# A change to a kernel

A Trainium2 kernel in Tile. Each change is traced through the code before it is run; then its result is given, and at the end why.

## The inputs

From the reference program:

~~~python
kernel_name = 'mk_gnn_preln_d1_gnn_r8_3d1fe4'
_drawn_inputs = setup_inputs
def setup_inputs(seed: int=0):
    np.random.seed(seed)
    _w = jnp.asarray
    def _rec_inputs():
        import jax
        import jax.numpy as jnp
        _gk = jax.random.key(seed)
        x = -0.0002117 + 1 * jax.random.normal(jax.random.fold_in(_gk, 1), (12500, 256), jnp.float32)
        src = jax.random.randint(jax.random.fold_in(_gk, 2), (200000,), 0, 12500, jnp.int32)
        dst = jax.random.randint(jax.random.fold_in(_gk, 3), (200000,), 0, 12500, jnp.int32)
        _o = jnp.argsort(dst, stable=True)
        src = src[_o]
        dst = dst[_o]
        return (x, src, dst)
    x, src, dst = _rec_inputs()
    def _L0_gnn_setup():
        import jax, jax.numpy as jnp
        import numpy as np
        N = 12500
        D = 256
        E = 37500
        BN_EPS = 1e-05
        def _batchnorm(x, gamma, beta):
            mean = jnp.mean(x, axis=0)
            var = jnp.var(x, axis=0)
            return (x - mean) * jax.lax.rsqrt(var + BN_EPS) * gamma + beta
        key = jax.random.key(seed)
        ks = jax.random.split(key, 8)
        h = jax.random.normal(ks[0], (N, D), dtype=jnp.float32)
        edge_index = jax.random.randint(ks[1], (2, E), 0, N, dtype=jnp.int64)
        W1 = jax.random.normal(ks[2], (D, 2 * D), dtype=jnp.float32) / np.sqrt(D)
        b1 = jnp.zeros((2 * D,), dtype=jnp.float32)
        g1 = jnp.ones((2 * D,), dtype=jnp.float32)
        bt1 = jnp.zeros((2 * D,), dtype=jnp.float32)
        W2 = jax.random.normal(ks[3], (2 * D, D), dtype=jnp.float32) / np.sqrt(2 * D)
        b2 = jnp.zeros((D,), dtype=jnp.float32)
        g2 = jnp.ones((D,), dtype=jnp.float32)
        bt2 = jnp.zeros((D,), dtype=jnp.float32)
        eps_gin = jnp.zeros((), dtype=jnp.float32)
        return {'h': h, 'edge_index': edge_index, 'W1': W1, 'b1': b1, 'g1': g1, 'bt1': bt1, 'W2': W2, 'b2': b2, 'g2': g2, 'bt2': bt2, 'eps_gin': eps_gin}
    _L0_gnn_all = _L0_gnn_setup()
    _L0_gnn_in = {k: v for k, v in _L0_gnn_all.items() if k in ('W1', 'b1', 'g1', 'bt1', 'W2', 'b2', 'g2', 'bt2', 'eps_gin')}
    del _L0_gnn_all
    return {'x': x, 'src': src, 'dst': dst, 'L0_gnn_W1': _L0_gnn_in['W1'], 'L0_gnn_b1': _L0_gnn_in['b1'], 'L0_gnn_g1': _L0_gnn_in['g1'], 'L0_gnn_bt1': _L0_gnn_in['bt1'], 'L0_gnn_W2': _L0_gnn_in['W2'], 'L0_gnn_b2': _L0_gnn_in['b2'], 'L0_gnn_g2': _L0_gnn_in['g2'], 'L0_gnn_bt2': _L0_gnn_in['bt2'], 'L0_gnn_eps_gin': _L0_gnn_in['eps_gin']}
def setup_inputs(seed=0):
    import zlib
    import numpy as np
    out = dict(_drawn_inputs(seed))
    spreads = {'L0_gnn_b1': (0.0, 0.8),
     'L0_gnn_g1': (1.0, 0.2),
     'L0_gnn_bt1': (0.0, 0.302),
     'L0_gnn_b2': (0.0, 0.8),
     'L0_gnn_g2': (1.0, 0.2),
     'L0_gnn_bt2': (0.0, 0.1)}
    factors = {}
    for name, (base, spread) in spreads.items():
        noise = np.random.default_rng([zlib.crc32(name.encode()), seed]).standard_normal(out[name].shape)
        drawn = base * np.exp(spread * noise) if base else spread * noise
        out[name] = jnp.asarray(drawn.astype(out[name].dtype))
    for name, factor in factors.items():
        out[name] = (out[name] * factor).astype(out[name].dtype)
    return out
~~~

## The kernel

This version passes the check below. Parts that the changes do not touch are left out, as marked.

~~~python
import functools
from contextlib import ExitStack
import concourse.bass as bass
import concourse.tile as tile
from concourse import mybir
# ... lines 6 to 11 stand in the diff
PSUM = bass.MemoryType.PSUM
DRAM = bass.MemoryType.DRAM
# ... lines 14 to 28 stand in the diff
CLOSE = 5
@with_exitstack
def kernel_body(
# ... lines 32 to 46 left out
):
    nc = tc.nc
    N, D = x.shape
    E = src.shape[0]
    H = w1.shape[1]
    DC = D // P
    HC = H // P
    CH = P * R
    NCH = -(-N // CH)
    assert N % R == 0 and E // P >= LEAD * GT
    chunks = []
    for g in range(NCH):
        rows = min(CH, N - g * CH)
        chunks.append((g * CH, rows // R))
    NTILE = -(-E // P)
    full_tiles = E // P
    left = E - full_tiles * P
# ... lines 64 to 69 stand in the diff
    consts = ctx.enter_context(tc.tile_pool(name="consts", bufs=1))
    dram = ctx.enter_context(tc.tile_pool(name="dram", bufs=1, space=DRAM))
    h_tab = dram.tile([N, 2 * D], F32, name="h_tab")
    h_one = dram.tile([N, D], F32, name="h_one")
    def move(eng, sb, table, g, store):
        n0, w = chunks[g]
# ... lines 76 to 85 left out
    nc.gpsimd.iota(jp, pattern=[[1, P]], base=0, channel_multiplier=-1)
    ident = consts.tile([P, P], F32, name="ident")
# ... lines 88 to 92 left out
    srcT = consts.tile([P, NBLK * P], I32, name="srcT")
    dstT = consts.tile([P, NBLK * P], F32, name="dstT")
    shift = consts.tile([P, NG], F32, name="shift")
    base = consts.tile([P, NG], F32, name="base")
    flag = consts.tile([1, 1], I32, name="flag")
    col_i = consts.tile([P, WIDE], I32, name="col_i")
    row_i = consts.tile([P, 1], I32, name="row_i")
# ... lines 100 to 106 stand in the diff
    def slots(ga, t, n=1):
        for lo, hi, tile_ in ga:
            if lo <= t < hi:
                assert t + n <= hi
                return tile_[:, t - lo : t - lo + n, :]
# ... lines 112 to 129 left out
    at = 0
    for _, n in vec_list:
# ... lines 132 to 134 left out
    with ExitStack() as es:
        raw = es.enter_context(tc.tile_pool(name="raw", bufs=1))
        ps_t = es.enter_context(tc.tile_pool(name="ps_t", bufs=3, space=PSUM))
        ps_v = es.enter_context(tc.tile_pool(name="ps_v", bufs=1, space=PSUM))
        PART = NBLK * P
        whole = E // PART
# ... lines 141 to 154 left out
        at = 0
# ... lines 156 to 193 left out
        first = raw.tile([P, P], F32, name="first")
        nc.gpsimd.memset(first, 0.0)
        nc.gpsimd.memset(first[0:1, :], 1.0)
        pb = ps_v.tile([P, NG], F32, name="pb")
        nc.tensor.matmul(
# ... lines 199 to 204 stand in the diff
        nc.gpsimd.iota(row_i, pattern=[[0, 1]], base=0, channel_multiplier=1)
        for i in range(EARLY):
            for t in reversed(range(GT)):
                k = i * GT + t
                nc.gpsimd.indirect_dma_start(
                    out=slot(early[i], t), out_offset=None, in_=x,
                    in_offset=bass.IndirectOffsetOnAxis(ap=srcF if k == GT - 1 else srcE[:, k : k + 1], axis=0),
                )
        nc.vector.tensor_sub(shift, pb, place)
# ... lines 214 to 229 stand in the diff
            nc.scalar.activation(
                below[:rows, :n], v[:rows, t0 : t0 + n], AF.Relu, bias=zero[:rows], scale=-1.0,
                accum_out=cnt[:rows, 2 * k : 2 * k + 1],
            )
            nc.vector.reduce_max(top[:rows, k : k + 1], v[:rows, t0 : t0 + n], axis=mybir.AxisListType.X)
            nc.vector.tensor_scalar(
# ... lines 236 to 244 stand in the diff
        nc.vector.tensor_scalar(flag, some, 1.0, None, op0=OP.min)
        nc.scalar.copy(vcols, pv)
    st1 = consts.tile([P, HC, NCH, 6], F32, name="st1")
# ... lines 248 to 250 left out
    def merge(st, mv, count, upto):
# ... lines 252 to 254 left out
        both = st[:, :, upto - 1, :].rearrange("p f (k s) -> p f k s", s=3)
# ... lines 256 to 260 left out
    def norm(pool, st, mv, count, gamma, beta, bias, tag, upto=1):
# ... lines 262 to 264 left out
        of = pool.tile([P, count], F32, name="of" + tag)
# ... lines 266 to 276 left out
        sc, of, sd, mean = (t[:, f : f + 1] for t in to)
# ... lines 278 to 294 left out
        nb = ln.tile([P, R], F32, name="nb")
# ... lines 296 to 302 left out
    def fast():
        parts = []
        for n0, w in chunks:
            n = w * R
            parts.append([(c, min(P, n - c * P)) for c in range(-(-n // P))])
        def pieces(g):
            whole = sum(rows == P for _, rows in parts[g])
# ... lines 310 to 312 left out
        def carry(eng, sb, table, g, store):
            n0 = chunks[g][0]
# ... lines 315 to 322 left out
        with ExitStack() as fs:
            keep = fs.enter_context(tc.tile_pool(name="keep", bufs=1))
            norm1 = [keep.tile([P, HC], F32, name=name) for name in ("sc1", "of1", "sd1", "mean1")]
            sc1, of1 = norm1[:2]
            four_of = lambda t, at: t[:, at : at + R, :].rearrange("p a b -> p (a b)").rearrange(
                "p (d n) -> p d n", d=DC
            )
            pair0 = [four_of(lands[k][1], 0) for k in range(EARLY)] + [four_of(lands[1][0], at) for at in (0, R)]
            h_cols = dram.tile([NCH, P, DC, CH], F32, name="h_cols")
            t_tab = dram.tile([NCH, P, HC, CH], F32, name="t_tab")
            with ExitStack() as es:
# ... lines 334 to 354 stand in the diff
                nc.vector.tensor_copy(col, col_i)
                row = keep.tile([P, 1], F32, name="row")
# ... lines 357 to 362 stand in the diff
                    st = sel.tile([P, n, 3], F32, name="st" + tag, bufs=3)
                    waited = tag == "g" and wait_for(k, nc.vector)
# ... lines 365 to 379 left out
                def scale(tag, k):
# ... lines 381 to 384 left out
                    nb = sel.tile([P, n], F32, name="nb" + tag, bufs=3)
# ... lines 386 to 413 left out
                def h_halves(g):
# ... lines 415 to 419 left out
                    carry(nc.sync, both_place.rearrange("p c k d -> p c (k d)"), h_tab, g, store=True)
                def turn(g):
# ... lines 422 to 428 stand in the diff
                            )
                        pcs[g].append(ph)
# ... lines 431 to 439 left out
                groups = [(t0, min(GT, NTILE - t0)) for t0 in range(0, NTILE, GT)]
                gathered = {i: early[i] for i in range(EARLY)}
                landing = [tc.alloc_semaphore(f"whole{k}") for k in range(AHEAD + 1 + RING)]
# ... lines 443 to 449 stand in the diff
                    if i >= LEAD:
                        pair = rows_pool.tile([P, 2 * GT, D], F32, name="gt")
                        ga = ((0, GT, pair.rearrange("p (t k) d -> p t (k d)", k=2)),)
                    elif k < EARLY:
                        ga = early[k]
                    else:
                        ga = ((0, GT, singles[k - EARLY]),)
                    for t in reversed(range(t0, t0 + n)):
                        rows = left if t == full_tiles else P
                        fetch = nc.gpsimd.indirect_dma_start(
                            out=slot(ga, t - t0)[:rows], out_offset=None, in_=x if i < LEAD else h_tab,
                            in_offset=bass.IndirectOffsetOnAxis(ap=srcT[:rows, t : t + 1], axis=0),
                        )
                        if i < NG - 2:
                            tc.no_tile_sem_insts.add(fetch.ins.name)
                            tc.add_to_no_dep_group(f"rows{i}", fetch.ins)
                            fetch.then_inc(inside if t > t0 else landing[place_of(i)], 16)
                    if i < NG - 2:
                        uses[place_of(i)] += 1
                        arrival[i] = landing[place_of(i)], 16 * uses[place_of(i)]
                    gathered[i] = ga
                def wait_for(i, eng):
                    if i in arrival:
                        eng.wait_ge(*arrival.pop(i))
                        return True
                def behind(i, reader):
                    tc.declare_no_dep(reader.ins, group=f"rows{i}", reason="its engine waits for the group's semaphore")
# ... lines 477 to 481 left out
                def reach(i):
                    lo, hi = span(i)
                    return range(max(lo, 0) // CH, -(-min(hi, N) // CH))
                zc, ohs, summed, zss, ats, placed, slices = {}, {}, {}, {}, {}, {}, {}
                def z_load(c):
                    n = chunks[c][1] * R
                    zc[c] = zcp.tile([P, DC, CH], F32, name="zc")
                    nc.sync.dma_start(zc[c][:, :, :n], h_cols[c, :, :, :n])
                def z_scale(c):
                    n = chunks[c][1] * R
# ... lines 492 to 498 stand in the diff
                        col[:, :P].unsqueeze(1).to_broadcast([P, n, P]),
                        dstT[:, t0 : t0 + n].unsqueeze(2).to_broadcast([P, n, P]),
                        op=OP.is_equal,
                    )
                halves = []
                def sum_place(i):
                    if i >= LEAD:
                        return ps_s.tile([P, 2, D], F32, name="ps")
                    if not halves:
                        pair = ps_s.tile([P, 2, D], F32, name="ps")
                        halves.extend((pair[:, 1, :], pair[:, 0, :]))
                    return halves.pop()
                def sums(i, among=()):
                    t0, n = groups[i]
                    ga, oh = gathered.pop(i), ohs.pop(i)
# ... lines 514 to 516 left out
                    at = {(k + 1) * n // (len(among) + 1): work for k, work in enumerate(among)}
                    for k, j in enumerate(order):
                        if k in at:
                            at[k]()
                        rows = left if t0 + j == full_tiles else P
# ... lines 522 to 529 left out
                def edges_at(i):
                    t0, n = groups[i]
                    w = width(i)
                    off = sel.tile([P, 1], F32, name="off")
                    nc.vector.tensor_sub(off, shift[:, i : i + 1], row)
                    to = sel.tile([P, GT], F32, name="to")
                    nc.vector.tensor_scalar(to[:, :n], dstT[:, t0 : t0 + n], off, None, op0=OP.add)
                    ohs[i] = []
# ... lines 538 to 544 stand in the diff
                            col[:, :w].unsqueeze(1).to_broadcast([P, m, w]),
                            to[:, k : k + m].unsqueeze(2).to_broadcast([P, m, w]),
                            op=OP.is_equal,
                        )
                        ohs[i] += [oh[:, j, :] for j in range(m)]
                def sums_at(i, among=()):
                    t0, n = groups[i]
                    ga, oh, w = gathered.pop(i), ohs.pop(i), width(i)
                    if i < NG - 1:
                        pz = [ps_s.tile([P, 2, D], F32, name="ps")[:, 0, :] for _ in range(DC)]
                    else:
                        pz = [ps_z.tile([P, DC, WIDE], F32, name="pz2")[:, 0, :] for _ in range(DC)]
                    at = {k * n // (len(among) + 1): work for k, work in enumerate(among, 1)}
                    for j in reversed(range(n)):
                        if n - 1 - j in at:
                            at[n - 1 - j]()
                        rows = left if t0 + j == full_tiles else P
# ... lines 562 to 566 left out
                                    rhs=oh[j][:rows].bitcast(F32R),
                                    start=(j == n - 1 and k == 0), stop=(j == 0 and k == 1),
                                )
# ... lines 570 to 575 stand in the diff
                            zss[i], ps.rearrange("p k d -> p d k"), axis=mybir.AxisListType.X, op=OP.add
                        )
                    else:
                        copy(zss[i], ps)
                def spots(i):
                    ats[i] = sel.tile([P, WIDE], F32, name="at", bufs=3)
                    n = width(i)
                    nc.vector.tensor_scalar(ats[i][:, :n], col[:, :n], shift[:, i : i + 1], None, op0=OP.is_equal)
                def put(i):
# ... lines 585 to 599 stand in the diff
                            for d in range(DC):
                                nc.vector.tensor_add(side[:, d, :], pz[d][:, a - lo : b - lo], side[:, d, :])
                            continue
                        nc.vector.tensor_add(side, pz[:, :, a - lo : b - lo], side)
                def slice_of(c, f):
                    n = chunks[c][1] * R
# ... lines 606 to 612 stand in the diff
                            rhs=zc[c][:, d, :n], start=(d == 0), stop=(d == DC - 1),
                        )
                    slices[c, f] = ph
                    if f == HC - 1:
                        del zc[c]
                def take(c, f, copy=nc.scalar.copy):
# ... lines 619 to 625 stand in the diff
                    copy(ts[:, :n], ph[:, :n])
                    eng.dma_start(t_tab[c, :, f, :n], ts[:, :n])
                def finish(c):
# ... lines 629 to 634 left out
                        relu_of(pair0[f // DC], f)
                    for part in (2, 3):
                        for k in range(DC):
# ... lines 638 to 647 stand in the diff
                    gather(i)
                for i in range(FRONT):
                    edges(i)
                for k in range(2):
                    look(gathered[k], GT // 2, "g", k)
                    root("g", k)
                scale("g", 0)
                relus(gathered[0], GT, gathered[0], "g", 0)
# ... lines 656 to 677 stand in the diff
                    if i + 1 < LEAD:
                        relus(gathered[i + 1], GT, gathered[i + 1], "g", i + 1)
                    if i < NCH:
# ... lines 681 to 695 left out
                        h_halves(i)
                    for c in scales.get(i, ()):
                        z_scale(c)
# ... lines 699 to 705 stand in the diff
                    queue = queue[1:]
                    def slice_ups():
                        for c, f in taken:
                            slice_of(c, f)
# ... lines 710 to 721 stand in the diff
                        gather(i + AHEAD)
                    if i == DIRECT - 1:
                        for part, place in enumerate(pair0):
                            nc.sync.dma_start(place, t_tab[part // 2, :, part % 2 * DC : part % 2 * DC + DC, :])
                    if i < DIRECT:
                        spots(i)
                    if i + FRONT < DIRECT:
# ... lines 729 to 736 stand in the diff
                        merge(st1, mv1, HC, NCH - 1)
                    while near < i:
                        if near < DIRECT:
# ... lines 740 to 743 left out
                        if near < DIRECT:
                            put(near)
                        near += 1
# ... lines 747 to 753 stand in the diff
                        slice_of(c, f)
                        take(c, f)
                    ready = [functools.partial(slice_and_take, c, f) for c, f in queue if c < NCH - 1]
# ... lines 757 to 765 left out
                    queue = []
                assert added == near == NG and whole == NCH and not zc, list(zc)
            tin = fs.enter_context(tc.tile_pool(name="tin", bufs=1, reuse_waits="tile"))
            ax, az, by, bv = ([], [], [], [])
            for k in range(2):
                for side, name in ((ax, "ax"), (az, "az"), (by, "by"), (bv, "bv")):
                    side.append(tin.tile([P, DC, CH], F32, name=f"{name}{k}"))
            ax.append(tin.tile([P, DC, CH], F32, name="ax2"))
# ... lines 774 to 779 left out
            late = fs.enter_context(tc.tile_pool(name="late", bufs=1, reuse_waits="tile"))
# ... lines 781 to 784 left out
            xin = fs.enter_context(tc.tile_pool(name="xin", bufs=XIN, reuse_waits="tile"))
# ... lines 786 to 798 left out
            with tc.tile_pool(name="ps_y", bufs=2, space=PSUM, reuse_waits="tile") as ps_y:
# ... lines 800 to 987 left out
            with tc.tile_pool(name="ps_o", bufs=4, space=PSUM, reuse_waits="tile") as ps_o:
# ... lines 989 to 1031 left out
    def general():
        NT = -(-(N + P + 1) // P) * P
        agg = [dram.tile([NT, D], F32, name=f"agg{k}") for k in range(COPIES)]
        with ExitStack() as gs_:
            keep = gs_.enter_context(tc.tile_pool(name="gkeep", bufs=1))
# ... lines 1037 to 1040 left out
            spare = keep.tile([P, 1], F32, name="spare")
# ... lines 1042 to 1049 left out
            with tc.tile_pool(name="gln", bufs=3) as ln, tc.tile_pool(name="zer", bufs=1) as zp:
# ... lines 1051 to 1074 left out
            with ExitStack() as es:
                ps_row = es.enter_context(tc.tile_pool(name="ps_row", bufs=2, space=PSUM))
# ... lines 1077 to 1079 left out
                acc = es.enter_context(tc.tile_pool(name="acc", bufs=4))
# ... lines 1081 to 1083 left out
                def gather(i):
                    t0, n = groups[i]
                    gs = []
                    for t in range(t0, t0 + n):
                        gt = gat.tile([P, D], F32, name="ggt")
                        nc.gpsimd.indirect_dma_start(
                            out=gt, out_offset=None, in_=h_one,
                            in_offset=bass.IndirectOffsetOnAxis(ap=srcT[:, t : t + 1], axis=0),
                        )
                        gs.append(gt)
                    gathered[i] = gs
                def add_up(i):
                    q, n = groups[i]
                    row = ps_row.tile([P, GROUP, P], F32, name="row")
# ... lines 1098 to 1101 left out
                    same = sel.tile([P, GROUP, P], F32, name="same")
# ... lines 1103 to 1108 left out
                    shift = sel.tile([P, GROUP], F32, name="shift")
# ... lines 1110 to 1222 left out
                    ot = ysb.tile([P, R, D], F32, name="got")
                    nc.vector.tensor_add(ot[:w], po[:w], xt[:w])
                    move(nc.scalar, ot, out, g, store=True)
    off = nc.values_load(flag, min_val=0, max_val=1, skip_runtime_bounds_check_because="it is 0 or 1")
# ... lines 1227 to 1248 left out
    shape = tuple(inputs["x"].shape)
# ... lines 1250 to 1254 left out
~~~

## The check

Each version is built for the chip and then run in the instruction-level simulator with its race detector on. The run must end, and the outputs must be finite and agree with the reference within bounds. A version can fail by a data race, a semaphore race, a deadlock, NaN or inf, wrong values, a read of memory that it has not written, or a refusal by the build. The simulator fills memory that was never written with NaN and refuses most reads of bytes that still belong to an earlier tile. Tile gives a tile its slot at its first write; tiles of one tag take their slots in the order in which the code first writes them, while other ready work may be reordered; a deadlock over slots is found when the kernel is built.

## Change 1, to the kernel above

~~~diff
--- before.py
+++ after.py
@@ -6,6 +6,7 @@
 from concourse._compat import with_exitstack
 F32 = mybir.dt.float32
 F32R = mybir.dt.float32r
+F8 = mybir.dt.float8e4
 I32 = mybir.dt.int32
 AF = mybir.ActivationFunctionType
 OP = mybir.AluOpType
@@ -14,15 +15,22 @@
 P = 128
 R = 4
 EPS = 1e-5
-GT = 12
+GT = 10
 MARGIN = 64
 AHEAD = 4
 LEAD = 30
 EARLY = 2
 FRONT = 2
-RING = 4
+RING = 3
 LOW = 8
+HIGH = 4
 XIN = 1
+SETS = 2
+JOINT = 12
+WIN = 12
+BLK = 10
+PACE = 2
+RINGS = 12
 COPIES = 2
 GROUP = 4
 GAHEAD = 3
@@ -64,6 +72,17 @@
     NG = -(-NTILE // GT)
     assert max(LEAD, NCH) < NG - CLOSE
     STEP = -(-N * P * GT // E)
+    LINE = NG - SETS * JOINT
+    LAST = LINE - CLOSE
+    ENTER = [LAST - 1 - -(-JOINT // PACE)]
+    ENTER = [(LEAD + ENTER[0]) // 2, ENTER[0]]
+    zones = [range(ENTER[z] + z * JOINT, ENTER[z] + (z + 1) * JOINT) for z in range(SETS)]
+    counted = [i for zone in zones for i in zone]
+    line = [i for i in range(NG) if i not in counted]
+    pos = {i: k for k, i in enumerate(line)}
+    NT = len(counted) * GT
+    ROWS = GT * WIN
+    assert ENTER[0] > LEAD + 4 and GT * WIN <= P and zones[-1][-1] < NG - CLOSE - 2
     WIDE = P + 2 * MARGIN
     NBLK = -(-max(NTILE, NG * GT) // P)
     PU = -(-max(NTILE, NG * GT) // NBLK)
@@ -100,7 +119,7 @@
     srcE = consts.tile([P, EARLY * GT], I32, name="srcE")
     srcF = consts.tile([P, 1], I32, name="srcF")
     lands = [
-        (consts.tile([P, LOW, D], F32, name=f"gta{k}"), consts.tile([P, GT - LOW, D], F32, name=f"gtb{k}"))
+        (consts.tile([P, LOW, D], F32, name=f"gta{k}"), consts.tile([P, HIGH, D], F32, name=f"gtb{k}"))
         for k in range(EARLY)
     ]
     early = [((0, LOW, a), (LOW, GT, b)) for a, b in lands]
@@ -199,6 +218,12 @@
             pb, lhsT=first, rhs=dstT[:, : NG * GT].rearrange("p (g t) -> p g t", t=GT)[:, :, 0],
             start=True, stop=True,
         )
+        pf = ps_v.tile([P, NT], F32, name="pf")
+        for z, zone in enumerate(zones):
+            nc.tensor.matmul(
+                pf[:, z * JOINT * GT : (z + 1) * JOINT * GT], lhsT=first,
+                rhs=dstT[:, zone[0] * GT : (zone[-1] + 1) * GT], start=True, stop=True,
+            )
         place = raw.tile([P, NG], I32, name="place")
         nc.gpsimd.iota(place, pattern=[[STEP, NG]], base=-MARGIN, channel_multiplier=0)
         nc.gpsimd.iota(col_i, pattern=[[1, WIDE]], base=0, channel_multiplier=0)
@@ -214,16 +239,20 @@
         nc.vector.tensor_copy(base, pb)
         rel = raw.tile([P, NG * GT], F32, name="rel")
         relative(rel, pb)
+        within = raw.tile([P, NT], F32, name="within")
+        for z, zone in enumerate(zones):
+            at = slice(z * JOINT * GT, (z + 1) * JOINT * GT)
+            nc.vector.tensor_sub(within[:, at], dstT[:, zone[0] * GT : (zone[-1] + 1) * GT], pf[:, at])
         below = raw.tile([P, NG * GT], F32, name="below")
-        top = raw.tile([P, 3], F32, name="top")
-        cnt = raw.tile([P, 6], F32, name="cnt")
+        top = raw.tile([P, 4], F32, name="top")
+        cnt = raw.tile([P, 8], F32, name="cnt")
         nc.vector.memset(cnt, 0.0)
-        ends = raw.tile([P, 2], F32, name="ends")
-        for k, end in enumerate((P, 2 * MARGIN + 1)):
+        ends = raw.tile([P, 3], F32, name="ends")
+        for k, end in enumerate((P, 2 * MARGIN + 1, WIN)):
             nc.vector.memset(ends[:, k : k + 1], float(1 - end))
         zero = raw.tile([P, 1], F32, name="zero")
         nc.vector.memset(zero, 0.0)
-        checks = [(rel, 0, P, full_tiles, 0), (shift, 0, P, NG, 1)]
+        checks = [(rel, 0, P, full_tiles, 0), (shift, 0, P, NG, 1), (within, 0, P, NT, 2)]
         if left:
             checks.append((rel, full_tiles, left, 1, 0))
         for k, (v, t0, rows, n, e) in enumerate(checks):
@@ -236,9 +265,9 @@
                 cnt[:rows, 2 * k + 1 : 2 * k + 2], top[:rows, k : k + 1], ends[:rows, e : e + 1], 0.0,
                 op0=OP.add, op1=OP.max,
             )
-        pc = ps_v.tile([P, 6], F32, name="pc")
+        pc = ps_v.tile([P, 8], F32, name="pc")
         nc.tensor.matmul(pc[:1, :], lhsT=ones, rhs=cnt, start=True, stop=True)
-        both = raw.tile([1, 6], F32, name="both")
+        both = raw.tile([1, 8], F32, name="both")
         nc.vector.tensor_copy(both, pc[:1, :])
         some = raw.tile([1, 1], F32, name="some")
         nc.vector.reduce_sum(some, both, axis=mybir.AxisListType.X)
@@ -334,21 +363,94 @@
                 rows_pool = es.enter_context(tc.tile_pool(name="rows", bufs=RING))
                 sel = es.enter_context(tc.tile_pool(name="sel", bufs=2))
                 zcp = es.enter_context(tc.tile_pool(name="zc", bufs=4))
-                tsp = es.enter_context(tc.tile_pool(name="ts", bufs=4))
+                tsp = es.enter_context(tc.tile_pool(name="ts", bufs=2))
                 ps_i = es.enter_context(tc.tile_pool(name="ps_i", bufs=1, space=PSUM))
                 ps_s = es.enter_context(tc.tile_pool(name="ps_s", bufs=2, space=PSUM))
                 ps_z = es.enter_context(tc.tile_pool(name="ps_z", bufs=2, space=PSUM))
-                ps_t = es.enter_context(tc.tile_pool(name="ps_t2", bufs=3, space=PSUM))
+                wide = es.enter_context(tc.tile_pool(name="wide", bufs=1))
+                unit = es.enter_context(tc.tile_pool(name="unit", bufs=2))
+                banks = {}
+                bank_stack = ExitStack()
+                def open_banks(**sizes):
+                    bank_stack.close()
+                    for name, bufs in sizes.items():
+                        banks[name] = bank_stack.enter_context(
+                            tc.tile_pool(name="ps_" + name, bufs=bufs, space=PSUM, reuse_waits="tile")
+                        )
+                es.push(bank_stack)
+                open_banks(t=3)
                 es.enter_context(tc.manual_schedule())
                 lead = [rows_pool.tile([P, 2 * GT, D], F32, name="gt") for _ in range(RING)]
-                singles = [lead[2][:, :GT, :], lead[2][:, GT:, :], lead[3][:, :GT, :]]
-                x_places = [lead[0][:, R * k : R * (k + 1), :] for k in range(4)]
-                h_places = [lead[0][:, R * k : R * (k + 1), :] for k in (4, 5)] + [lead[1][:, :R, :]]
+                acc = [
+                    tile_[:, 2 * k : 2 * k + 2, :].rearrange("p k d -> p (k d)")
+                    for pair in lands for tile_ in pair for k in range(tile_.shape[1] // 2)
+                ]
+                lead_rows = wide.tile([P, RINGS, 2 * D], F32, name="stream").rearrange("p j (k d) -> p (j k) d", d=D)
+                spread = wide.tile([P, JOINT * GT * P // 4], F32, name="spread")
+                singles = [
+                    spread[:, : GT * D].rearrange("p (t d) -> p t d", d=D),
+                    lead_rows[:, :GT, :], lead_rows[:, GT : 2 * GT, :],
+                ]
+                x_places = [lead[1][:, R * k : R * (k + 1), :] for k in range(4)]
+                h_places = [lead[0][:, R * k : R * (k + 1), :] for k in range(3)]
                 col_places = [
-                    lead[1][:, R * k : R * (k + 1), :].rearrange("p c d -> p (c d)").rearrange("p (d n) -> p d n", d=DC)
-                    for k in (1, 2)
+                    lead[2][:, R * k : R * (k + 1), :].rearrange("p c d -> p (c d)").rearrange("p (d n) -> p d n", d=DC)
+                    for k in range(2)
                 ]
-                both_place = lead[3][:, GT : GT + 2 * R, :].rearrange("p (c k) d -> p c k d", k=2)
+                both_place = lead[0][:, 3 * R : 5 * R, :].rearrange("p (c k) d -> p c k d", k=2)
+                digits = spread.bitcast(F8).rearrange("p (j t b) -> p j t b", t=GT, b=P)
+                places_of = [slice(zone[0] * GT, (zone[-1] + 1) * GT) for zone in zones]
+                lowT = srcT.bitcast(F32)
+                spare = lead_rows[:, 2 * GT :, :].rearrange("p k d -> p (k d)")
+                def prepare():
+                    at = 0
+                    def scratch(rows, cols, kind=F32):
+                        nonlocal at
+                        at += cols
+                        return spare[:rows, at - cols : at].bitcast(kind)
+                    small = ps_z.tile([P, 2, D], F32, name="pz2")
+                    tops, spot = small[:, 0, : JOINT * GT], small[:ROWS, 1, : len(counted)]
+                    where = scratch(GT, ROWS, I32)
+                    nc.gpsimd.iota(where, pattern=[[1, ROWS]], base=0, channel_multiplier=-WIN)
+                    wheref, beyond, pick = (scratch(GT, ROWS) for _ in range(3))
+                    nc.vector.tensor_copy(wheref, where)
+                    nc.vector.tensor_scalar(beyond, wheref, 0.0, None, op0=OP.is_ge)
+                    nc.vector.scalar_tensor_tensor(pick, wheref, float(WIN), beyond, op0=OP.is_lt, op1=OP.mult)
+                    heads, begin = (scratch(GT, len(counted), I32) for _ in range(2))
+                    headf, off = (scratch(GT, len(counted)) for _ in range(2))
+                    part, partf = scratch(P, JOINT * GT, I32), scratch(P, JOINT * GT)
+                    for z, zone in enumerate(zones):
+                        of = slice(z * JOINT, (z + 1) * JOINT)
+                        nc.scalar.dma_start(
+                            heads[:, of],
+                            bass.AP(
+                                tensor=dst.tensor, offset=dst.offset + zone[0] * GT * P,
+                                ap=[[P, GT], [GT * P, JOINT], [1, 1]],
+                            ),
+                        )
+                        nc.gpsimd.iota(
+                            begin[:, of], pattern=[[STEP, JOINT]], base=STEP * zone[0] - MARGIN, channel_multiplier=WIN
+                        )
+                        here = places_of[z]
+                        nc.tensor.matmul(
+                            tops, lhsT=ident[:, 0:1].to_broadcast([P, P]), rhs=dstT[:, here], start=True, stop=True
+                        )
+                        nc.vector.tensor_sub(dstT[:, here], dstT[:, here], tops)
+                        nc.vector.tensor_scalar(part, srcT[:, here], 7, None, op0=OP.arith_shift_right)
+                        nc.vector.tensor_copy(partf, part)
+                        nc.vector.scalar_tensor_tensor(
+                            dstT[:, here], partf, float(WIN), dstT[:, here], op0=OP.mult, op1=OP.add
+                        )
+                        nc.vector.tensor_scalar(part, srcT[:, here], P - 1, None, op0=OP.bitwise_and)
+                        nc.vector.tensor_copy(lowT[:, here], part)
+                    nc.vector.tensor_copy(headf, heads)
+                    nc.vector.tensor_sub(off, headf, begin)
+                    nc.tensor.matmul(spot, lhsT=pick, rhs=off, start=True, stop=True)
+                    for z, zone in enumerate(zones):
+                        nc.vector.tensor_scalar(
+                            shift[:ROWS, zone[0] : zone[-1] + 1], spot[:, z * JOINT : (z + 1) * JOINT],
+                            row[:ROWS], None, op0=OP.add,
+                        )
                 near_pe = ps_i.tile([P, WIDE + NG], F32, name="col")
                 col, start = near_pe[:, :WIDE], near_pe[:, WIDE:]
                 nc.vector.tensor_copy(start, base)
@@ -357,6 +459,7 @@
                 nc.vector.tensor_copy(row, row_i)
                 relative(dstT, start)
                 nc.vector.tensor_scalar(shift, shift, row, None, op0=OP.add)
+                prepare()
                 moments, scaled = {}, {}
                 def look(v, pairs, tag, k):
                     n = 2 * pairs
@@ -422,7 +525,7 @@
                     ht = hts.pop(g)
                     pcs[g] = []
                     for d in range(DC):
-                        ph = ps_t.tile([P, CH], F32, name="ph")
+                        ph = banks["t"].tile([P, CH], F32, name="ph")
                         for c in range(len(parts[g])):
                             nc.tensor.transpose(
                                 ph[:, c * P : (c + 1) * P], ht[:, c, d * P : (d + 1) * P], ident
@@ -443,7 +546,7 @@
                 inside = tc.alloc_semaphore("inside")
                 uses, arrival = [0] * len(landing), {}
                 def place_of(i):
-                    return i % (AHEAD + 1) if i < LEAD else AHEAD + 1 + i % RING
+                    return i % (AHEAD + 1) if i < LEAD else AHEAD + 1 + pos[i] % RING
                 def gather(i):
                     t0, n = groups[i]
                     k = i % (AHEAD + 1)
@@ -492,7 +595,7 @@
                     nc.scalar.activation(zc[c][:, :, :n], zc[c][:, :, :n], AF.Copy, scale=gin1)
                 def edges(i):
                     t0, n = groups[i]
-                    ohs[i] = sel.tile([P, GT, P], F32, name="oh", bufs=FRONT + 2)
+                    ohs[i] = sel.tile([P, GT, P], F32, name="oh", bufs=FRONT + 1)
                     oh = ohs[i][:, :n, :]
                     nc.vector.tensor_tensor(
                         oh.bitcast(F32R) if i >= LEAD else oh,
@@ -538,7 +641,7 @@
                     per = GT * P // w
                     for k in range(0, n, per):
                         m = min(per, n - k)
-                        oh = sel.tile([P, GT, P], F32, name="oh", bufs=FRONT + 2)
+                        oh = sel.tile([P, GT, P], F32, name="oh", bufs=FRONT + 1)
                         oh = oh.rearrange("p t c -> p (t c)")[:, : m * w].rearrange("p (t c) -> p t c", c=w)
                         nc.vector.tensor_tensor(
                             oh.bitcast(F32R),
@@ -570,6 +673,12 @@
                     placed[i] = pz
                 def hold(i, copy=nc.scalar.copy):
                     zss[i] = sel.tile([P, D], F32, name="zs", bufs=3)
+                    if i in counted:
+                        nc.vector.tensor_reduce(
+                            zss[i][:ROWS], acc[counted.index(i) % JOINT][:ROWS].rearrange("p (k d) -> p d k", k=2),
+                            axis=mybir.AxisListType.X, op=OP.add,
+                        )
+                        return
                     ps = summed.pop(i)
                     if i >= LEAD:
                         nc.vector.tensor_reduce(
@@ -585,15 +694,17 @@
                     zs, at = zss.pop(i), ats.pop(i)
                     pz = ps_z.tile([P, DC, WIDE], F32, name="pz2")
                     n = width(i)
+                    rows = ROWS if i in counted else P
                     for d in range(DC):
                         nc.tensor.matmul(
-                            pz[:, d, :n], lhsT=zs[:, d * P : (d + 1) * P], rhs=at[:, :n], start=True, stop=True
+                            pz[:, d, :n], lhsT=zs[:rows, d * P : (d + 1) * P], rhs=at[:rows, :n], start=True, stop=True
                         )
                     placed[i] = pz
                 def add(i):
                     lo, hi = span(i)
                     pz = placed.pop(i)
                     for c in reach(i):
+                        assert all(c != waiting for _, waiting in to_scale), (i, c)
                         a, b = max(lo, c * CH, 0), min(hi, (c + 1) * CH, N)
                         side = zc[c][:, :, a - c * CH : b - c * CH]
                         if isinstance(pz, list):
@@ -606,7 +717,7 @@
                     if c == NCH - 1 and f >= 2:
                         ph = ps_z.tile([P, DC, WIDE], F32, name="pz2").rearrange("p d w -> p (d w)")
                     else:
-                        ph = ps_t.tile([P, CH], F32, name="ph")
+                        ph = banks["t"].tile([P, CH], F32, name="ph")
                     for d in range(DC):
                         nc.tensor.matmul(
                             ph[:, :n], lhsT=w1s[:, d, f * P : (f + 1) * P],
@@ -619,7 +730,7 @@
                     n = chunks[c][1] * R
                     ph = slices.pop((c, f))
                     nc.vector.bn_stats(st1[:, f, c, :], ph[:, :n])
-                    keep_t(c, f, ph, copy, nc.scalar)
+                    keep_t(c, f, ph, copy, nc.sync)
                 def keep_t(c, f, ph, copy, eng):
                     n = chunks[c][1] * R
                     ts = tsp.tile([P, CH], F32, name="ts")
@@ -638,10 +749,114 @@
                             relu_of(pair0[part], part % 2 * DC + k)
                     for f in range(HC):
                         keep_t(c, f, slices.pop((c, f)), nc.vector.tensor_copy, nc.sync)
-                def first(c):
-                    return min(i for i in range(NG) if c in reach(i))
-                def last(c):
-                    return max(i for i in range(NG) if c in reach(i))
+                touching = {c: [i for i in range(NG) if c in reach(i)] for c in range(NCH)}
+                def added_at(i):
+                    if i in counted:
+                        k = counted.index(i)
+                        return ENTER[k // JOINT] + k % JOINT // PACE
+                    return min(i + 4, LEAD) if pos[i] < LEAD else pos[i] + 1
+                blocks = [(a * P, min(P, N - a * P)) for a in range(-(-N // P))]
+                NB = len(blocks)
+                units = []
+                for z in range(SETS):
+                    for r in range(-(-NB // BLK)):
+                        for j in range(JOINT):
+                            units.append((z, r, j, z * NB + r * BLK + BLK * j // JOINT, min(BLK, NB - r * BLK)))
+                least = [min(u[3] for u in units[k:]) for k in range(len(units))]
+                marked, fill_of, counts, products = {}, {}, {}, {}
+                loaded = 0
+                def h_loads(n):
+                    nonlocal loaded
+                    upto = least[n] + len(ring) if n < len(units) else 0
+                    upto = min(upto, max(u[3] + u[4] for u in units))
+                    while loaded < upto:
+                        n0, rows = blocks[loaded % NB]
+                        nc.sync.dma_start(ring[loaded % len(ring)][:rows], h_tab[n0 : n0 + rows, :])
+                        loaded += 1
+                def tiles_of(n):
+                    z, _, j, _, _ = units[n]
+                    at = zones[z][j] * GT
+                    return slice(at, at + GT)
+                def marks(n):
+                    if n >= len(units):
+                        return
+                    z, r, j, b0, nb = units[n]
+                    if r == 0:
+                        nc.vector.tensor_tensor(
+                            digits[:, j], col[:, :P].unsqueeze(1).to_broadcast([P, GT, P]),
+                            lowT[:, tiles_of(n)].unsqueeze(2).to_broadcast([P, GT, P]), op=OP.is_equal, saturate=False,
+                        )
+                    mk = unit.tile([P, GT, BLK * WIN], F8, name="mk")
+                    done = 0
+                    while done < nb:
+                        a0 = (b0 + done) % NB
+                        m = min(nb - done, NB - a0)
+                        w = m * WIN
+                        nc.vector.scalar_tensor_tensor(
+                            mk[:, :, done * WIN : done * WIN + w],
+                            col[:, :w].unsqueeze(1).to_broadcast([P, GT, w]), float(a0 * WIN),
+                            dstT[:, tiles_of(n)].unsqueeze(2).to_broadcast([P, GT, w]),
+                            op0=OP.add, op1=OP.is_equal, saturate=False,
+                        )
+                        done += m
+                    marked[n] = mk
+                def fill(n, t0, m):
+                    _, _, j, _, nb = units[n]
+                    w = nb * WIN
+                    if n not in counts:
+                        counts[n] = unit.tile([P, BLK, ROWS], F32, name="counts")
+                    pm = banks["c"].tile([P, CH], F32, name="pm")[:, : m * w].rearrange("p (t w) -> p t w", w=w)
+                    for k in range(m):
+                        nc.tensor.matmul(
+                            pm[:, k, :], lhsT=digits[:, j, t0 + k, :], rhs=marked[n][:, t0 + k, :w],
+                            start=True, stop=True,
+                        )
+                    nc.scalar.copy(
+                        counts[n][:, :nb, :].bitcast(F32R).rearrange("p a (t d) -> p t a d", d=WIN)[:, t0 : t0 + m],
+                        pm.rearrange("p t (a d) -> p t a d", d=WIN),
+                    )
+                def weigh(n, k0, k1):
+                    _, _, _, b0, nb = units[n]
+                    if k0 == 0:
+                        products[n] = ps_z.tile([P, DC, WIDE], F32, name="pz2").rearrange("p d w -> p (d w)")
+                    for k in range(k0, min(k1, nb)):
+                        rows = blocks[(b0 + k) % NB][1]
+                        nc.tensor.matmul(
+                            products[n][:ROWS], lhsT=counts[n][:rows, k, :].bitcast(F32R),
+                            rhs=ring[(b0 + k) % len(ring)][:rows].bitcast(F32R),
+                            start=(k == 0), stop=(k == nb - 1),
+                        )
+                def collect(n):
+                    _, r, j, _, _ = units[n]
+                    got = products.pop(n)[:ROWS]
+                    del counts[n]
+                    if r == 0:
+                        nc.scalar.copy(acc[j][:ROWS], got)
+                    else:
+                        nc.vector.tensor_add(acc[j][:ROWS], got, acc[j][:ROWS])
+                def fills_of(n):
+                    nb = units[n][4]
+                    per = CH // (nb * WIN)
+                    return [(t, min(per, GT - t)) for t in range(0, GT, per)]
+                def close_unit(n):
+                    weigh(n, 0, BLK)
+                    collect(n)
+                def unit_step(n):
+                    z = units[n][0]
+                    open_ = n - 1 if n and units[n - 1][0] == z and n - 1 in counts else None
+                    if n == 0:
+                        marks(0)
+                        h_loads(0)
+                    marks(n + 1)
+                    todo = fills_of(n)
+                    for k, (t0, m) in enumerate(todo):
+                        if open_ is not None and k == 2:
+                            weigh(open_, 0, BLK // 2)
+                        fill(n, t0, m)
+                    if open_ is not None:
+                        weigh(open_, 0 if len(todo) < 3 else BLK // 2, BLK)
+                        collect(open_)
+                    h_loads(n)
                 for g in range(3):
                     x_chunk(g)
                 for i in range(EARLY, min(AHEAD, NG)):
@@ -656,22 +871,24 @@
                 look_chunk(0)
                 root("c", 0)
                 queue, loads, scales, taken = [], {}, {}, []
+                to_scale = []
                 for c in range(NCH):
-                    k = min(max(first(c) - 2, c + 2), NG - CLOSE - 1)
+                    begins = min(added_at(i) for i in touching[c])
+                    k = min(max(begins - 5, c + 2), LAST - 1)
                     loads.setdefault(k, []).append(c)
-                    scales.setdefault(min(max(first(c) + 1, c + 3), NG - CLOSE), []).append(c)
-                    assert c + 1 < k <= first(c) + 4 and c < LEAD - AHEAD
+                    scales.setdefault(min(max(begins - 2, c + 3), LAST), []).append(c)
+                    assert c + 1 < k < begins and c < LEAD - AHEAD
                 added = whole = 0
-                for i in range(NG - CLOSE):
+                for i in range(LEAD):
                     before = added
-                    gather(i + AHEAD)
+                    gather(line[i + AHEAD])
                     if 0 < i <= NCH:
                         turn(i - 1)
                     if i + 1 < LEAD:
                         scale("g", i + 1)
                     if i < NCH:
                         scale("c", i)
-                    edges(i + FRONT)
+                    edges(line[i + FRONT])
                     if i >= 2:
                         spots(i - 2)
                         hold(i - 2)
@@ -699,7 +916,7 @@
                     def puts():
                         if i >= 3:
                             put(i - 3)
-                    while last(whole) < before:
+                    while touching[whole][-1] < before:
                         queue += [(whole, f) for f in range(HC)]
                         whole += 1
                     taken = queue[:1]
@@ -710,12 +927,82 @@
                     sums(i, (puts, slice_ups))
                     for c in loads.get(i, ()):
                         z_load(c)
-                near = NG - CLOSE - 2
                 for c, f in taken:
                     take(c, f)
-                put(near - 1)
-                for i in range(near, NG - CLOSE):
-                    spots(i)
+                while added <= LEAD - 4:
+                    add(added)
+                    added += 1
+                assert added == LEAD - 3 and LEAD > NCH
+                done = set(range(added))
+                open_banks(c=2, t=1)
+                stream = wide.tile([P, RINGS, 2 * D], F32, name="stream")
+                ring = [stream[:, k, :] for k in range(RINGS)]
+                marks_from = 0
+                times = []
+                for z in range(SETS):
+                    lo, hi = (LEAD, ENTER[0] - 1) if z == 0 else (ENTER[z - 1] + 1, ENTER[z] - 1)
+                    each = len(units) // SETS
+                    times += [lo + k * (hi - lo) / each for k in range(each)]
+                assert each % JOINT == 0
+                ran = 0
+                to_load = sorted((k, c) for k, cs in loads.items() for c in cs if k >= LEAD)
+                to_scale += sorted((k, c) for k, cs in scales.items() for c in cs if k >= LEAD)
+                def open_chunks(s):
+                    while to_load and to_load[0][0] <= s and len(zc) < 4:
+                        z_load(to_load.pop(0)[1])
+                def scale_chunks(s):
+                    while to_scale and to_scale[0][0] <= s and to_scale[0][1] in zc:
+                        z_scale(to_scale.pop(0)[1])
+                for s in range(LEAD, LAST):
+                    i = line[s]
+                    gather(line[s + AHEAD])
+                    open_chunks(s)
+                    fresh = [line[s - 1]]
+                    if s == LEAD:
+                        spots(LEAD - 2)
+                        hold(LEAD - 2)
+                        fresh = [LEAD - 3, LEAD - 2, LEAD - 1]
+                    for z in range(SETS):
+                        if s == ENTER[z]:
+                            close_unit(ran - 1)
+                        if s >= ENTER[z]:
+                            fresh += zones[z][PACE * (s - ENTER[z]) : PACE * (s - ENTER[z] + 1)]
+                    for k in fresh:
+                        if k not in zss:
+                            spots(k)
+                            hold(k)
+                    scale_chunks(s)
+                    edges(line[s + FRONT])
+                    def place_all():
+                        for k in fresh:
+                            put(k)
+                            add(k)
+                            done.add(k)
+                    def slice_now():
+                        if queue:
+                            c, f = queue.pop(0)
+                            slice_of(c, f)
+                            take(c, f)
+                    now = []
+                    while ran + len(now) < len(units) and times[ran + len(now)] < s + 1:
+                        now.append(ran + len(now))
+                    ran += len(now)
+                    works = [functools.partial(unit_step, n) for n in now]
+                    works.insert(min(1, len(works)), functools.partial(sums, i))
+                    works.insert(min(2, len(works)), place_all)
+                    works.insert(min(4, len(works)), slice_now)
+                    if len(queue) > 3:
+                        works.insert(1, slice_now)
+                    for work in works:
+                        work()
+                    while whole < NCH and all(k in done for k in touching[whole]):
+                        queue += [(whole, f) for f in range(HC)]
+                        whole += 1
+                assert ran == len(units) and not counts
+                open_banks(t=3)
+                added = near = NG - CLOSE - 1
+                assert done == set(range(added)), sorted(set(range(added)) - done)
+                spots(near)
                 DIRECT = NG - 2
                 for i in range(NG - CLOSE, NG + 1):
                     if i + AHEAD < NG:
@@ -729,8 +1016,8 @@
                         edges(i + FRONT)
                     if DIRECT <= i + 1 < NG:
                         edges_at(i + 1)
-                    for c in scales.get(i, ()):
-                        z_scale(c)
+                    open_chunks(i - NG + LINE)
+                    scale_chunks(i - NG + LINE)
                     if i == NG - 1:
                         assert whole == NCH - 1
                         sums_at(i)
@@ -747,7 +1034,7 @@
                     while added < near:
                         add(added)
                         added += 1
-                    while whole < NCH and last(whole) < added:
+                    while whole < NCH and touching[whole][-1] < added:
                         queue += [(whole, f) for f in range(HC)]
                         whole += 1
                     def slice_and_take(c, f):
~~~

### Trace

1. The hunks in order.
- Constants: `F8`, `GT` 12→10, `RING` 4→3, new `HIGH`, `SETS`, `JOINT`, `WIN`, `BLK`, `PACE`, `RINGS`.
- `LINE`, `LAST`, `ENTER`, `zones`, `counted`, `line`, `pos`, `NT`, `ROWS`.
- `gtb` has `HIGH` rows.
- New PSUM tile `pf` in `ps_v`.
- `within`, wider `top`, `cnt`, `ends`, `pc`, `both`.
- Pools `wide`, `unit`, switchable `banks`; `ts` 2 bufs; new places in `lead`, `stream`, `spread`; `acc` over `lands`; `prepare()`.
- `turn`, `slice_of` use `banks["t"]`; `place_of` uses `pos`; `oh` has 3 bufs.
- `hold` and `put` handle counted groups; `add` gets an assert on `to_scale`; the store in `take` moves to `nc.sync`.
- Unit functions `h_loads`, `marks`, `fill`, `weigh`, `collect`, `unit_step`.
- The main loop splits at `LEAD`; a new loop over `range(LEAD, LAST)`; the closing loop uses `open_chunks`.

2. Numbers. E=200000 gives NTILE=1563, left=64, NG=157, STEP=80, NCH=25, NBLK=13 (1664 columns, 1570 used). LINE=133, LAST=128, ENTER=[75,121], zones 75..86 and 133..144, NT=240, ROWS=120. The asserts hold: 75>34, 120≤128, 144<150. NB=98 gives 10 rounds × 12 × 2 = 240 units, `each`=120.

3. Does `within` trip the flag? A tile of 128 sorted edges at 16 edges per node spans about 8 nodes, and the check allows at most 11. An excess on one of 240 tiles is a tail event, and it only sets `flag`, which by its use selects `general()`. The `shift` check allows 0..128: the drift of group heads around 80·g has a spread of about √(12500/4/16)≈14 nodes against a margin of 64.

4. PSUM. Preamble: `ps_t` 3 banks if it has one tag, and `ps_v` holds `pe`, `pb`, `pf`, `pc`, `pv`: 8 of 8. `pf` is 960 bytes, two `start=True` groups that each end at once, so nothing accumulates over cleared bits. In `fast`: `near_pe` is 256+157=413 floats, one bank; `ps_s` 2; `ps_z` 2, with `small` [P,2,256] the same 2 KiB under tag `pz2`; `banks` 3 or 2+1. Total 8. `pm` holds per=512//120=4 tiles, 480 columns; for nb=8, per=5 and w=96, again 480.

5. SBUF per partition. `rows` 3×20480=61440; `stream` 24576; `spread` 15360; `zc` 16384; `ts` 4096; `mk` 2×1200; `counts` 2×4800; `oh` 3×5120; `lands` 24576; `srcT`+`dstT` 13312; `zs`+`at` 6144. Sum 193248. The previous version's corresponding sum: 98304+16384+8192+24576+24576+13312+6144=191488. Growth is under 2 KiB; `w1s`, `st1` and the rest are left out, so the total cannot be formed.

6. `prepare` scratch. `spare` is rows 20..23 of `lead_rows`, 1024 floats; use is 120+360+48+48+240=816. `singles[1:]` take rows 0..19, disjoint. Each scratch piece is written before its read: `where` by iota, `heads` and `begin` in both zone halves before `headf` and `off`. The GpSimd iotas write only SBUF destinations. `tensor_sub(dstT, dstT, tops)` and `tensor_scalar(shift, spot, row)` have one PSUM input each. The `heads` DMA reads up to element 144·1280+9·128, inside E; its runs are single elements, 120 descriptors.

7. Arithmetic of a counted group g, tile t. After `prepare`, `dstT` = (src>>7)·12 + (dst − first dst of the tile) and `lowT` = src&127. `spot[r]` = head − (80g−64) − 12·t with t=r//12, and adding `row` gives head − lo + d, the column `spots` compares with `col`. `shift` rows 120..127 keep old values, and `put` cuts to `rows = ROWS`. `hold` writes `zss[i][:ROWS]`, the same rows that `put` reads. `lowT` overwrites `srcT` only in counted columns, which `gather(line[...])` never uses.

8. Block coverage. For unit (z,r,j), b0 = 98z+10r+10j//12. Rounds 0..8 cover 90 blocks from offset o, round 9 covers 8 more with wrap modulo 98: each block once. `marks` compares col + a0·12 with `dstT`; w ≤120 ≤ 256, and 97·12+11 is exact in fp32. Counts reach 128 at most and sit in fp32 PSUM. Block 97 has 84 rows; `h_loads` and `weigh` both cut to `rows`. `weigh` writes 512 columns, one bank, `start` at k=0 only.

9. The ring. At n=0, `least`=0, blocks 0..11 load; unit 11 needs 9..18. In `unit_step(n)`, `h_loads(n)` follows `weigh(n-1)` and loads up to least[n]+12, which is at least b0+nb of unit n when least[n]=b0. Round 9: b0=90..99, then unit 120 has b0=98. So least[119]=98, loads reach block 109, unit 119 needs 99..106. Unit 119 closes at s=75. `times[120]`=76, so no step of set 1 runs before: ran−1=119. `h_loads(120)` goes to 110 and overwrites nothing further. The last unit needs 197..204; the cap is max(b0+nb): round 8 gives 98+89+10=197, round 9 gives 197+8=205. Covered.

10. Reuse of `digits` and `acc` across sets. `marks(n+1)` comes first in `unit_step(n)`: `marks(120)` has r=0, j=0 and rewrites `digits[:,0]` during step 119, which fills with j=11; j=0 was last used at unit 108. Inside set 0, `marks(12)` has r=1. `acc[j]` of zone 0 is read by `hold` at s=75+j//2, up to s=80. Set 1 times are 76+k·44/120: unit 120+j runs at s=⌊76+0.367j⌋ and is collected one unit later. j=0 is collected at 76, held at 75; j=2 collected at 77, held 76; j=5 at 78 against 77; j=10 at 80 against 80, with `hold` before `works` in that trip; j=11 at 80, the same. No overwrite precedes its read in program order.

11. Landing semaphores. `place_of` uses `pos[i] % 3`, matching the `gt` allocation order along `line`. With AHEAD=4 and three slots, `gather(line[s+4])` needs the slot of position s+1, whose `sums` is written one trip later on TensorE. The gather on GpSimd waits for that release; does `sums(s+1)` wait on GpSimd work behind it? Its own gather was issued earlier, so no cycle through GpSimd. The first pairs (positions 30..32, gathered at i=26..28) take `lead` slots; `lead[0]` is used by `h_halves(24)` and `turn(24)` at i≤25. Position 33, gathered at i=29, waits for `sums(30)`. Each landing has one group in flight, which fits the Trainium skill's "DMA: Bandwidth & Descriptors" rule of one semaphore per in-flight slot.

12. Untracked gathers against new tenants. Groups 2 to 29 land in `spread`, `lead_rows` and `lands` with `no_tile_sem_insts`. Later writers (`digits`, `ring`, `acc`) follow readers of the same tiles that waited on `arrival`, and `stream` takes its slot after release. How Tile treats the write-after-write edge from an untracked gather to `marks` or `collect` rests on `behind` calls that are left out.

13. `zc` slots. Four slots; `open_chunks` guards `len(zc) < 4`. Zone 0 (columns 5936..7072, chunks 11..13) is added at s=75..80, while line group 87 is added at step 76 (pos 75), chunk 13: progress doubles to triples, about 240 columns a trip, and a chunk frees only after four slices at one or two per trip. If a load is held back, `add` meets its assert or a missing `zc[c]`. From s=70 loads for chunks 11..13 are due with 10 open: four. Chunk 10 completes near s=71 and drains by 74; chunk 14 (group 88, step 77) scales at 75 and needs a slot, which 10 frees. Chunk 15 starts at group 95, step 84. The schedule fits narrowly.

14. Forecast. No printed line gives a certain fault. Possible ones, in order met: a build refusal (SBUF margin, fp8 operands, `saturate`, the `zc` assert in zone 1), then a race on reused landing tiles. The riskiest new access is `collect` overwriting `acc[j]` at s=80, closed by `hold(k)` standing before `works`. The version is expected to pass, with moderate confidence.

Verdict before the run: it passes the check (chance of passing: 57 in 100).

### Result

The version passed the check. It also gave the right result on a Trainium2 chip.

## Why change 1 passed

A near version deadlocked:

~~~text
DeadlockException: Deadlock detected!
Tile gta0_3503 (needed by I-3551, InstDMACopy from kernel.py::772) is waiting for a slot of tag 'gta0' (without tag= or offset=, a tile's tag is its name) of pool 'consts' (bufs=1); all of that tag's slots are held by gta0_79.
Tile mk_3641 (needed by I-3642, InstTensorScalarPtr from kernel.py::793) is waiting for a slot of tag 'mk' (without tag= or offset=, a tile's tag is its name) of pool 'unit' (bufs=2); all of that tag's slots are held by mk_3564, mk_3608.
[cut]
~~~

From that version to this one (the hunks that bear on the fault; 4 others are left out):

~~~diff
--- before.py
+++ after.py
@@ -118,10 +119,8 @@
     srcE = consts.tile([P, EARLY * GT], I32, name="srcE")
     srcF = consts.tile([P, 1], I32, name="srcF")
-    def landings():
-        return [
-            (consts.tile([P, LOW, D], F32, name=f"gta{k}"), consts.tile([P, HIGH, D], F32, name=f"gtb{k}"))
-            for k in range(EARLY)
-        ]
-    lands = landings()
+    lands = [
+        (consts.tile([P, LOW, D], F32, name=f"gta{k}"), consts.tile([P, HIGH, D], F32, name=f"gtb{k}"))
+        for k in range(EARLY)
+    ]
     early = [((0, LOW, a), (LOW, GT, b)) for a, b in lands]
     def slots(ga, t, n=1):
@@ -358,5 +357,5 @@
                 "p (d n) -> p d n", d=DC
             )
-            pair0, ring = [], []
+            pair0 = [four_of(lands[k][1], 0) for k in range(EARLY)] + [four_of(lands[1][0], at) for at in (0, R)]
             h_cols = dram.tile([NCH, P, DC, CH], F32, name="h_cols")
             t_tab = dram.tile([NCH, P, HC, CH], F32, name="t_tab")
@@ -383,10 +382,13 @@
                 es.enter_context(tc.manual_schedule())
                 lead = [rows_pool.tile([P, 2 * GT, D], F32, name="gt") for _ in range(RING)]
-                acc = wide.tile([P, JOINT, 2 * D], F32, name="acc")
+                acc = [
+                    tile_[:, 2 * k : 2 * k + 2, :].rearrange("p k d -> p (k d)")
+                    for pair in lands for tile_ in pair for k in range(tile_.shape[1] // 2)
+                ]
+                lead_rows = wide.tile([P, RINGS, 2 * D], F32, name="stream").rearrange("p j (k d) -> p (j k) d", d=D)
                 spread = wide.tile([P, JOINT * GT * P // 4], F32, name="spread")
-                acc_rows = acc.rearrange("p j (k d) -> p (j k) d", d=D)
                 singles = [
                     spread[:, : GT * D].rearrange("p (t d) -> p t d", d=D),
-                    acc_rows[:, :GT, :], acc_rows[:, GT : 2 * GT, :],
+                    lead_rows[:, :GT, :], lead_rows[:, GT : 2 * GT, :],
                 ]
                 x_places = [lead[1][:, R * k : R * (k + 1), :] for k in range(4)]
@@ -845,5 +847,5 @@
                     if n == 0:
                         marks(0)
-                    h_loads(n)
+                        h_loads(0)
                     marks(n + 1)
                     todo = fills_of(n)
@@ -855,4 +857,5 @@
                         weigh(open_, 0 if len(todo) < 3 else BLK // 2, BLK)
                         collect(open_)
+                    h_loads(n)
                 for g in range(3):
                     x_chunk(g)
@@ -933,8 +936,6 @@
                 done = set(range(added))
                 open_banks(c=2, t=1)
-                ring += [
-                    tile_[:, 2 * k : 2 * k + 2, :].rearrange("p k d -> p (k d)")
-                    for pair in landings() for tile_ in pair for k in range(tile_.shape[1] // 2)
-                ]
+                stream = wide.tile([P, RINGS, 2 * D], F32, name="stream")
+                ring = [stream[:, k, :] for k in range(RINGS)]
                 marks_from = 0
                 times = []
@@ -1000,6 +1001,4 @@
                 assert ran == len(units) and not counts
                 open_banks(t=3)
-                lands[:] = landings()
-                pair0 += [four_of(lands[k][1], 0) for k in range(EARLY)] + [four_of(lands[1][0], at) for at in (0, R)]
                 added = near = NG - CLOSE - 1
                 assert done == set(range(added)), sorted(set(range(added)) - done)
~~~

The riskiest new part is the block ring for `h_tab` and the accumulators, both placed in reused SBUF. The near version built `ring` from a second `landings()` call, which asks for a new tile of tag `gta0` in `consts` (`bufs=1`). The message gives the rule: that tile's first write, DMA I-3551, waits because the only slot is held by `gta0_79`. What still holds `gta0_79` is not in the printed part of the message. The wait on `mk` is likely a consequence: TensorE stands behind a `weigh` that needs the ring, so no `fill` frees an `mk` slot.

This version allocates `lands` once, and `acc` and `pair0` are views of it, so no `gta0` slot is requested again. The ring is `stream = wide.tile([P, RINGS, 2 * D], F32, name="stream")`, also a second tile of a one-slot tag. The printed uses of the first, `singles[1:]` (groups below `LEAD`) and `spare`, are all written before that line. The printed uses of `gta0_79` in the near version, through `early`, also stood before its second `landings()` call, so this order alone does not explain why one slot is freed and the other was not; the runs show only that `stream` gets its slot and the second `gta0` did not.

The order also matters. At n=12 `least` is 10, so `h_loads(12)` loads block 21 into slot 9, which unit 11 (blocks 9..18) still reads. The near version wrote that load before `weigh(open_, ...)`; here it follows `collect(open_)`. That second fault is traced only, not run.

The trace in hindsight. The forecast was right. Steps 9 and 10 hold: loads follow `weigh`, and `hold` precedes `collect`. Step 9 is right in "`h_loads(120)` goes to 110 and overwrites nothing further": the bound 110 is exclusive, so block 109 is the last. Step 10 is right in "j=11 at 80, the same": unit 131 is collected in step 132, at 76+12·44/120=80.4, so s=80 holds; its `hold` is at 75+11//2=80, and the order stands. Step 12 touched the `stream` slot, the near version's kind of failure, in one clause and rested on left-out `behind` calls. Steps 5 and 13 were partly estimates. Step 13 is false in three counts, by its own span of 256 columns from 80g−64: the load of chunk 13 is due at s=71, not 70; chunk 10 is complete at s=72 (group 71) and its last slice runs at 75, not 74, so chunk 14 is loaded and scaled at 76, one trip before its first `add`; chunk 15 starts at group 94, step 83, not group 95, step 84. The result settles SBUF fit, fp8 operands, `saturate` and the `zc` asserts.

To carry over. When a change reuses SBUF by allocating a tag again in a `bufs=1` pool, check that every use of the earlier tile, through any view, can finish before the new tile's first write. On the printed lines that check alone would not have caught the near version; a view of the one tile avoids the second request. For a ring, check that each refill is written after the last reader of that slot.
